# A change to a kernel

A Trainium2 kernel in raw Bass. Each change is traced through the code before it is run; then its result is given, and at the end why.

## The inputs

The reference program's inputs, by name, type and shape:

~~~text
x: float32 [8, 112, 512]
ctx_2048: float32 [8, 375, 512]
mask_BxSx4224_bf0: bool [8, 112, 1056]
L0_xattn_wq: float32 [512, 512]
L0_xattn_wk: float32 [512, 512]
L0_xattn_wv: float32 [512, 512]
L0_xattn_wo: float32 [512, 512]
L0_ffn_gate_weight: float32 [8, 512]
L0_ffn_gate_up_proj: float32 [8, 2048, 512]
L0_ffn_down_proj: float32 [8, 512, 1024]
~~~

## The kernel

This version passes the check below. Parts that the changes do not touch are left out, as marked.

~~~python
import concourse.bass as bass
from concourse import mybir
from contextlib import ExitStack
F32 = mybir.dt.float32
F32R = mybir.dt.float32r
BF16 = mybir.dt.bfloat16
I32 = mybir.dt.int32
U32 = mybir.dt.uint32
ACT = mybir.ActivationFunctionType
ALU = mybir.AluOpType
AX = mybir.AxisListType
NB = 8
S = 112
D = 512
KT = D // 128
C = 375
NEW = 0
CTX = S
KEYS = S + C
KP = KEYS + 1
CROWS = [128, 128, C - 256]
NE = 8
I = 1024
IT = I // 128
# ... lines 25 to 32 stand in the diff
EPS = 1e-5
PAIRS = NB // 2
ZW = 1028
UW = 2 * D + D
def build_kernel(nc, x, ctxt, wq, wk, wv, wo, gate_w, units, out):
    slots = nc.dram_tensor("slots", (ROWS, RW), F32, kind="Internal").ap()
    stack = ExitStack()
    with stack:
        def sem(name):
            return stack.enter_context(nc.semaphore(name))
        def pb(name):
            return stack.enter_context(nc.psum_tensor(name, [128, 512], F32))
        top = [(nc.sbuf_base + 63) // 64 * 64]
        def at(name, shape, dt, offset):
            return nc.alloc_sbuf_tensor_at(name, shape, dt, offset=offset)
        def size(shape, dt):
# ... lines 49 to 52 left out
        def sb(name, shape, dt):
            offset = top[0]
            top[0] += size(shape, dt)
            return at(name, shape, dt, offset)
        ident = sb("ident", [128, 128], F32)
        zero = sb("zero", [128, ZW], F32)
# ... lines 59 to 61 left out
        ebase = sb("ebase", [S, NE], F32)
        padid = sb("padid", [128, 2], F32)
        half = sb("half", [128, 8], F32)
        minus = sb("minus", [S, 1], F32)
        iotai = sb("iotai", [128, 24], I32)
        w_all = sb("w_all", [S, NB, 2], F32)
        row_all = sb("row_all", [S, NB, 2], I32)
# ... lines 69 to 72 left out
        aspare = sb("aspare", [1, 1], F32)
# ... lines 74 to 76 left out
        mr_all = sb("mr_all", [S, NB, 2], F32)
        ve_all = sb("ve_all", [S, NB], F32)
        mr = sb("mr", [S, 2, 2], F32)
        st2 = sb("st2", [S, 2, 6], F32)
        mv2 = sb("mv2", [S, 2, 2], F32)
        ve2 = sb("ve2", [S, 2, 1], F32)
        rs2 = sb("rs2", [S, 2, 1], F32)
        mx = sb("mx", [S, 2, 1], F32)
        nm = sb("nm", [S, 2, 1], F32)
        esum = sb("esum", [S, 2, 1], F32)
        rinv = sb("rinv", [S, 2, 1], F32)
        lgs = sb("lgs", [S, 2, 8], F32)
        mx8 = sb("mx8", [S, 2, 8], F32)
        ix8 = sb("ix8", [S, 2, 8], U32)
        ixf = sb("ixf", [S, 2, 2], F32)
        mask = sb("mask", [S, 2, 2, 8], F32)
# ... lines 93 to 102 stand in the diff
        dl = sb("dl", [S, 2, 1], F32)
        el = sb("el", [S, 2, 1], F32)
        el1 = sb("el1", [S, 2, 1], F32)
        wts = sb("wts", [S, 2, 2], F32)
        idx = [[sb(f"idx{a}{s}", [S, 1], I32) for s in range(2)] for a in range(2)]
        gwT = sb("gwT", [128, KT, NE], F32)
        o_xn2 = top[0]
        xn2_all = sb("xn2_all", [S, NB, D], F32)
        xr = [sb(f"xr{a}", [S, 2, RW], F32) for a in range(2)]
        o_w = top[0]
        wTh = [None] * 4
        wTl = [None] * 4
        for n in range(4):
            wTh[n] = sb(f"wTh{n}", [128, KT, D], F32R)
            wTl[n] = sb(f"wTl{n}", [128, KT, D], F32R)
        wnat = [at(f"wnat{n}", [128, KT, D], F32, o_xn2 + n * KT * D * 4) for n in range(2)]
        o_x = top[0]
        x_all = sb("x_all", [S, NB, D], F32)
# ... lines 121 to 151 left out
        GU = 8
# ... lines 153 to 155 left out
        hs = [at(f"hs{n}", [128, CAP], F32, o_s + 8256 + n * 1024) for n in range(2)]
        hf = [at(f"hf{n}", [128, CAP], F32, o_s + 10304 + n * 1024) for n in range(2)]
# ... lines 158 to 161 left out
        eh = [at(f"eh{n}", [128, KT, CAP], F32R, o_x + n * 8192) for n in range(2)]
        el_ = [at(f"el_{n}", [128, KT, CAP], F32R, o_x + n * 8192 + 4096) for n in range(2)]
        ys = at("ys", [128, 2, D], F32, o_e)
        hh = [at(f"hh{n}", [128, CAP], F32R, o_e + 4096 + n * 1024) for n in range(2)]
        hl = [at(f"hl{n}", [128, CAP], F32R, o_e + 6144 + n * 1024) for n in range(2)]
        T = [pb(f"T{n}") for n in range(3)]
        PJ = [pb(f"PJ{n}") for n in range(2)]
        SC = [pb(f"SC{n}") for n in range(2)]
        R = pb("R")
# ... lines 171 to 180 left out
        const_step = sem("const_step")
# ... lines 182 to 184 left out
        x_T, x_hi, x_lo = sem("x_T"), sem("x_hi"), sem("x_lo")
        pj, pj_hi, pj_lo = sem("pj"), sem("pj_hi"), sem("pj_lo")
        c_T, c_hi, c_lo = sem("c_T"), sem("c_hi"), sem("c_lo")
        v_hi, v_lo = sem("v_hi"), sem("v_lo")
        vn_mm, vn_hi, vn_lo = sem("vn_mm"), sem("vn_hi"), sem("vn_lo")
        scores, negmax, expd, sum_inv = sem("scores"), sem("negmax"), sem("expd"), sem("sum_inv")
        a_T, a_hi, a_lo = sem("a_T"), sem("a_hi"), sem("a_lo")
        attn, attn_out = sem("attn"), sem("attn_out")
        o_T, o_hi, o_lo = sem("o_T"), sem("o_hi"), sem("o_lo")
        wo_mm, x2_ok = sem("wo_mm"), sem("x2_ok")
        x2_stat, x2_rstd, x2_norm, x2_copy = sem("x2_stat"), sem("x2_rstd"), sem("x2_norm"), sem("x2_copy")
        x2_T, x2_Tok = sem("x2_T"), sem("x2_Tok")
        logits, masked, prefix, rows_ok = sem("logits"), sem("masked"), sem("prefix"), sem("rows_ok")
        gap_ready, gap_exp = sem("gap_ready"), sem("gap_exp")
        total, most_ok = sem("total"), sem("most_ok")
        vchain = sem("vchain")
# ... lines 201 to 208 stand in the diff
            for k in range(n):
                if within is not None and k == n // 2:
                    within()
                first = start and k == 0
                end = stop and k == n - 1
                nc.tensor.matmul(o, lh(k), rh(k), start=first, stop=False)
                nc.tensor.matmul(o, lh(k), rl(k), start=False, stop=False)
                last = nc.tensor.matmul(o, ll(k), rh(k), start=False, stop=end)
            return last
        def transposes(bank, blocks, rows=None):
            last = None
            for col, src, p, f in blocks:
                last = nc.tensor.transpose(bank[0:f, col:col + p], src, ident[0:p, 0:p])
            return last
        W0 = [T[0], T[1], T[2], SC[0]]
        def pe_w_rows(n, k, bank, rs):
# ... lines 225 to 252 left out
        def pe_scores(pe, a):
            hl_matmul(SC[a][0:S, 0:KP], lambda k: qTh[:, k, a * S:a * S + S], lambda k: qTl[:, k, a * S:a * S + S],
# ... lines 255 to 278 left out
        def pe_wo(pe, g, a, bank, within=None):
# ... lines 280 to 286 left out
        def pe_logits(pe, g, a, bank=R):
# ... lines 288 to 291 left out
            last.then_inc(logits, 1)
        def pe_prefix(pe, g, a):
            pe.wait_ge(masked, g + 1)
            o = R[0:S, 16 + 8 * a:24 + 8 * a]
            nc.tensor.matmul(o, tri[:, :], mboth[:, a, :], start=True, stop=False)
            nc.tensor.matmul(o, ones[:, :], msum[:, 1 - a, :], start=False, stop=True).then_inc(prefix, 1)
        u_in = [sem(f"u_in{n}") for n in range(NG)]
        xe_in = [sem(f"xe_in{n}") for n in range(2)]
        u_hi, u_lo = sem("u_hi"), sem("u_lo")
        e_T, e_hi, e_lo = sem("e_T"), sem("e_hi"), sem("e_lo")
        gu_mm, silu_ok, h_ok = sem("gu_mm"), sem("silu_ok"), sem("h_ok")
        y_mm, y_ok, yidx_ok = sem("y_mm"), sem("y_ok"), sem("yidx_ok")
        y_added, y_free = sem("y_added"), sem("y_free")
        o_zero, o_scat = sem("o_zero"), sem("o_scat")
        UB = 2 * IT
        LG = GU - 2
# ... lines 308 to 313 stand in the diff
            if u % IT == 0:
                pe.wait_ge(e_lo, 2 * (2 * it + e) + 2)
            wh, wl = uh[u % GU], ul[u % GU]
            for w in range(2):
                last = hl_matmul(PJ[u % 2][:, w * CAP:(w + 1) * CAP],
                                 lambda k: wh[:, w * D + 128 * k:w * D + 128 * k + 128],
                                 lambda k: wl[:, w * D + 128 * k:w * D + 128 * k + 128],
                                 lambda k: eh[e][:, k, :], lambda k: el_[e][:, k, :], KT)
            last.then_inc(gu_mm, 1)
        def pe_down(pe, it, u):
            i = u % IT
            pe.wait_ge(h_ok, it * UB + u + 1)
            if u == IT:
                pe.wait_ge(y_ok, 4 * it + 2)
# ... lines 328 to 334 stand in the diff
                last = nc.tensor.matmul(o, hl[b][:, s], wh, start=False, stop=i == IT - 1)
# ... lines 336 to 344 stand in the diff
                    if t == 0:
# ... lines 346 to 354 stand in the diff
            pe.wait_ge(wq_half, 16)
            for k in range(KT):
                pe_w_rows(0, k, W0[k], (0, 1))
            pe.wait_ge(w_in[0], 16)
            for k in range(KT):
                pe_w_rows(0, k, W0[k], (2, 3)).then_inc(w_T, 1)
            pe_xT(pe, 0, 0, SC[1])
            pe_xT(pe, 1, 1, R)
            pe.wait_ge(w_lo, 4)
            pe.wait_ge(x_lo, 2)
            pe_proj(pe, 0, 0, PJ[0])
            for k in range(KT):
                pe_w(pe, 1, k, W0[k])
            pe_proj(pe, 0, 1, PJ[1])
            pe.wait_ge(w_lo, 5)
            pe_w(pe, 2, 0, W0[0])
# ... lines 371 to 383 left out
            pe_cT(pe, 0, 0, 0, T[0])
            pe_w(pe, 3, 0, SC[1])
            pe.wait_ge(w_lo, 10)
            pe_cT(pe, 0, 0, 1, T[1])
            pe.wait_ge(w_lo, 11)
            pe_cT(pe, 0, 0, 2, T[2])
            pe.wait_ge(c_lo, 1)
            pe_cT(pe, 0, 0, 3, T[0])
# ... lines 392 to 397 left out
            pe_w(pe, 3, 2, SC[1])
            pe.wait_ge(ctx_in[1], 32)
            pe.wait_ge(c_lo, 2)
            pe_cT(pe, 1, 1, 0, T[1])
            pe.wait_ge(c_lo, 3)
            pe_cT(pe, 1, 1, 1, T[2])
# ... lines 404 to 408 left out
            pe_cT(pe, 1, 1, 2, T[0])
            pe.wait_ge(w_lo, 16)
            pe.wait_ge(c_lo, 5)
            pe_cT(pe, 1, 1, 3, T[1])
            def body(p, more):
# ... lines 414 to 416 left out
                pe_aT(pe, A, 0, T[0])
                pe.wait_ge(c_lo, 4 * B + 4)
                pe_scores(pe, 1)
                pe_attn(pe, A, 0, PJ[0], 2, lambda: pe_aT(pe, B, 1, T[1]))
                if more:
                    pe_xT(pe, NA, 0, T[2])
                    pe_xT(pe, NA + 1, 1, T[0])
                pe_attn(pe, B, 1, PJ[1], 0, lambda: pe_oT(pe, A, SC[0]))
                pe_wo(pe, A, 0, PJ[0], lambda: pe_oT(pe, B, SC[1]))
# ... lines 426 to 430 left out
                pe_x2T(pe, A, 0, T[1])
# ... lines 432 to 435 left out
                pe_x2T(pe, B, 1, T[2])
# ... lines 437 to 441 left out
                if more:
                    pe.wait_ge(ctx_in[0], 32 * p + 64)
                    pe_cT(pe, NA, 0, 0, T[0])
                    pe_cT(pe, NA, 0, 1, T[1])
                    pe.wait_ge(pj_lo, 4 * p + 6)
                    pe_proj(pe, p + 1, 3, PJ[1])
                    pe_cT(pe, NA, 0, 2, T[2])
                    pe.wait_ge(c_lo, 4 * NA + 1)
                    pe_cT(pe, NA, 0, 3, T[0])
                pe_prefix(pe, B, 1)
                if more:
# ... lines 453 to 455 left out
                    pe.wait_ge(c_lo, 4 * NA + 2)
                    pe_cT(pe, NA + 1, 1, 0, T[1])
                    pe.wait_ge(c_lo, 4 * NA + 3)
                    pe_cT(pe, NA + 1, 1, 1, T[2])
                    pe.wait_ge(pj_lo, 4 * p + 8)
                    pe.wait_ge(c_lo, 4 * NA + 4)
                    pe_scores(pe, 0)
                    pe_cT(pe, NA + 1, 1, 2, T[0])
                    pe.wait_ge(c_lo, 4 * NA + 5)
                    pe_cT(pe, NA + 1, 1, 3, T[1])
            with pe.Fori(0, PAIRS - 1) as p:
                body(p, True)
            body(PAIRS - 1, False)
            pe.wait_ge(rows_ok, NB)
            nc.tensor.matmul(PJ[0][0:S, 0:8], ones[:, :], msum[:, 1, :], start=True, stop=True).then_inc(total, 1)
            pe.wait_ge(xe_in[0], 16)
# ... lines 472 to 477 stand in the diff
            longest = pe.value_load(mosti[0:1, 0:1], min_val=0, max_val=TOK)
            with pe.If(longest > CAP):
                pe.wait_ge(y_ok, 2 * NE)
# ... lines 481 to 486 stand in the diff
        @block.scalar
        def _(act):
            def copy(o, i, s, n=1):
                nc.scalar.activation(o, i, ACT.Copy).then_inc(s, n)
            def hi_w(n, k, bank):
                act.wait_ge(w_T, 4 * n + k + 1)
                copy(wTh[n][:, k, :], bank[:, :], w_hi)
            def hi_x(g, a, bank):
                act.wait_ge(x_T, g + 1)
                copy(xTh[:, :, a * S:a * S + S], bank[:, 0:KT * S].rearrange("p (k t) -> p k t", k=KT), x_hi)
            def hi_pj(n, c, bank):
                act.wait_ge(pj, n)
                v = bank[:, 0:4 * S].rearrange("p (m t) -> p m t", m=2)
                m = 2 * (c % 2)
                if c < 2:
                    copy(qTh[:, m:m + 2, :], v, pj_hi)
                else:
                    copy(kTh[:, m:m + 2, :, 0:S], v.rearrange("p m (a t) -> p m a t", a=2), pj_hi)
            def hi_c(g, a, k):
                act.wait_ge(c_T, 4 * g + k + 1)
                copy(kTh[:, k, a, CTX:KEYS], T[(k + a) % 3][:, 0:C], c_hi)
# ... lines 508 to 514 left out
            def do_exp(g, a):
                act.wait_ge(negmax, g + 1)
                nc.scalar.activation(ex[a][:, 0:KEYS], SC[a][0:S, 0:KEYS], ACT.Exp, bias=nm[:, a, :],
# ... lines 518 to 521 left out
            def do_o(g, a, bank):
                act.wait_ge(attn, g + 1)
                act.wait_ge(sum_inv, g + 1)
                nc.scalar.activation(on[:, :], bank[0:S, :], ACT.Copy, scale=rinv[:, a, :]).then_inc(attn_out, 1)
# ... lines 526 to 540 left out
            hi_x(0, 0, SC[1])
# ... lines 542 to 553 left out
            hi_w(3, 0, SC[1])
# ... lines 555 to 559 left out
            hi_w(3, 2, SC[1])
# ... lines 561 to 566 left out
            def body(p, more):
# ... lines 568 to 570 left out
                hi_a(A, 0, T[0])
                do_exp(B, 1)
                hi_a(B, 1, T[1])
                do_o(A, 0, PJ[0])
                if more:
                    hi_x(NA, 0, T[2])
                    hi_x(NA + 1, 1, T[0])
                hi_o(A, 0, SC[0])
                do_o(B, 1, PJ[1])
                hi_o(B, 1, SC[1])
# ... lines 581 to 583 left out
                x2T_out(A, T[1])
# ... lines 585 to 588 left out
                x2T_out(B, T[2])
# ... lines 590 to 598 left out
                gap(B, 1)
                if more:
                    hi_v(0, p + 2)
                    hi_vn(NA, 0, PJ[0])
                    hi_c(NA + 1, 1, 0)
                    hi_c(NA + 1, 1, 1)
                    hi_v(1, p + 2)
                    hi_c(NA + 1, 1, 2)
                    hi_c(NA + 1, 1, 3)
            def hi_u(it, u):
                act.wait_ge(u_in[u % NG], 16 * (it * (UB // NG) + u // NG + 1))
                copy(uh[u % GU][:, :], ng[u % NG][:, :], u_hi)
            def hi_e(n, e, t, bank):
                act.wait_ge(e_T, n)
                copy(eh[e][:, :, 128 * t:128 * t + 128], bank[:, :].rearrange("p (k s) -> p k s", k=KT), e_hi)
            def y_out(it, e):
# ... lines 615 to 635 stand in the diff
            for u in range(NG):
                hi_u(0, u)
            hi_e(1, 0, 0, R)
# ... lines 639 to 644 stand in the diff
            act.wait_ge(most_ok, 1)
            longest = act.value_load(mosti[0:1, 0:1], min_val=0, max_val=TOK)
            with act.If(longest > CAP):
                for u in range(LG):
# ... lines 649 to 654 stand in the diff
        @block.vector
        def _(dve):
            v = nc.vector
            def lo(o, psum, hi, s):
                v.tensor_tensor(o, psum, hi.bitcast(F32), ALU.subtract).then_inc(s, 1)
            chain = [0, 0]
            def link(ins, plain=False):
                ins.then_inc(vchain, 1)
                chain[1] += 1
                dve.wait_ge(vchain, chain[0] + chain[1])
                if plain:
                    met()
            def met():
                v.memset(spare[0:1, 0:1], 0.0)
            def lo_w(n, k, bank):
                dve.wait_ge(w_hi, 4 * n + k + 1)
                lo(wTl[n][:, k, :], bank[:, :], wTh[n][:, k, :], w_lo)
            def stat_x(g, n, part):
                for b in range(g, g + n):
                    link(v.bn_stats(st[:, b % 2, :], x_all[:, b, :]), plain=True)
                    link(v.bn_aggr(mr_all[:, b, :], st[:, b % 2, :]))
                if part:
                    v.tensor_scalar(ve_all[:, part[0]:part[1]], mr_all[:, part[0]:part[1], 1], EPS, None, ALU.add)\
                        .then_inc(x_stat, 1)
            def norm_x(g, powers):
                dve.wait_ge(x_rstd, powers)
                link(v.tensor_copy(mr[:, :, :], mr_all[:, bass.ds(g, 2), :]))
                for a in range(2):
                    v.tensor_scalar(xn[a][:, :], x_all[:, g + a, :], mr[:, a, 0:1], mr[:, a, 1:2],
                                    ALU.subtract, ALU.mult).then_inc(x_norm, 1)
# ... lines 685 to 697 left out
            def lo_c(g, a, k):
                dve.wait_ge(c_hi, 4 * g + k + 1)
                lo(kTl[:, k, a, CTX:KEYS], T[(k + a) % 3][:, 0:C], kTh[:, k, a, CTX:KEYS], c_lo)
# ... lines 701 to 703 left out
            def do_max(g, a):
                dve.wait_ge(scores, g + 1)
                link(v.reduce_max(mx[:, a, :], SC[a][0:S, 0:KEYS], AX.X))
                v.tensor_scalar(nm[:, a, :], mx[:, a, :], -SCALE, None, ALU.mult).then_inc(negmax, 1)
# ... lines 708 to 716 left out
            def x2_stats(g, a, bank):
                dve.wait_ge(wo_mm, g + 1)
                v.tensor_tensor(x_all[:, g, :], bank[0:S, :], x_all[:, g, :], ALU.add).then_inc(x2_ok, 1)
                dve.wait_ge(x2_ok, g + 1)
                met()
                link(v.bn_stats(st2[:, a, :], x_all[:, g, :]), plain=True)
                link(v.bn_aggr(mv2[:, a, :], st2[:, a, :]))
                v.tensor_scalar(ve2[:, a, :], mv2[:, a, 1:2], EPS, None, ALU.add).then_inc(x2_stat, 1)
            def x2_norms(g, a, used):
                dve.wait_ge(x2_rstd, g + 1)
                dve.wait_ge(row_free[a], used)
                v.tensor_scalar(xr[a][:, 0, 0:D], x_all[:, g, :], mv2[:, a, 0:1], rs2[:, a, :],
                                ALU.subtract, ALU.mult).then_inc(x2_norm, 1)
            def topk(g, a, bank=R):
                dve.wait_ge(logits, g + 1)
                if a and bank is R:
                    dve.wait_ge(prefix, g)
                    v.tensor_copy(pos[:, 0, :], R[0:S, 16:24])
                link(v.tensor_copy(lgs[:, a, :], bank[0:S, 8 * a:8 * a + 8]), plain=True)
                link(v.max(mx8[:, a, :], lgs[:, a, :]), plain=True)
                link(v.max_index(ix8[:, a, :], mx8[:, a, :], lgs[:, a, :]))
                link(v.tensor_copy(ixf[:, a, :], ix8[:, a, 0:2]))
                v.tensor_scalar(mask[:, a, 0, :], iota8[:, :], ixf[:, a, 0:1], None, ALU.is_equal)
                link(v.tensor_scalar(mask[:, a, 1, :], iota8[:, :], ixf[:, a, 1:2], None, ALU.is_equal))
                v.tensor_tensor(mboth[:, a, :], mask[:, a, 0, :], mask[:, a, 1, :], ALU.add).then_inc(masked, 1)
                v.tensor_tensor(dl[:, a, :], mx8[:, a, 1:2], mx8[:, a, 0:1], ALU.subtract).then_inc(gap_ready, 1)
                dve.wait_ge(masked, g + 1)
                link(v.tensor_tensor(msum[:, a, :], msum[:, 1 - a, :], mboth[:, a, :], ALU.add))
            def rows(g, a):
# ... lines 746 to 757 stand in the diff
                v.tensor_copy(idx[a][0][:, :], rowf[:, a, 0:1])
                v.tensor_copy(idx[a][1][:, :], rowf[:, a, 1:2])
                v.tensor_copy(row_all[:, g, :], rowf[:, a, :]).then_inc(rows_ok, 1)
            dve.wait_ge(const_ready, 3)
            dve.wait_ge(x_in[0], 16)
            stat_x(0, 2, (0, 2))
            norm_x(0, 1)
            for k in range(KT):
                lo_w(0, k, W0[k])
            lo_x(0, 0, SC[1])
            lo_x(1, 1, R)
            lo_pj(1, 0, PJ[0])
            for k in range(KT):
                lo_w(1, k, W0[k])
            lo_pj(2, 1, PJ[1])
            lo_w(2, 0, W0[0])
# ... lines 774 to 783 left out
            lo_w(3, 0, SC[1])
# ... lines 785 to 789 left out
            lo_w(3, 2, SC[1])
# ... lines 791 to 796 left out
            stat_x(6, 2, (2, NB))
            def body(p, more):
# ... lines 799 to 801 left out
                lo_a(A, 0, T[0])
# ... lines 803 to 805 left out
                lo_a(B, 1, T[1])
                inv(B, 1)
                if more:
                    lo_x(NA, 0, T[2])
                    lo_x(NA + 1, 1, T[0])
                lo_o(A, 0, SC[0])
                lo_o(B, 1, SC[1])
# ... lines 813 to 836 left out
                else:
                    topk(A, 0)
                    dve.wait_ge(prefix, NB - 1)
                    link(v.tensor_copy(pos[:, 0, :], R[0:S, 16:24]))
# ... lines 841 to 843 left out
            def lo_u(it, u):
                dve.wait_ge(u_hi, it * UB + u + 1)
# ... lines 846 to 850 left out
            def experts(it, more=True):
                for u in range(UB):
                    e, i = u // IT, u % IT
                    b = u % 2
                    if i == 4:
                        link(v.scalar_tensor_tensor(yidt[:, e, :], xe[e][:, :, D + 1], 0.0, padid[:, :],
                                                    ALU.is_equal, ALU.mult))
                        v.scalar_tensor_tensor(yidx[:, e, :], xe[e][:, :, D + 1], -1.0, yidt[:, e, :],
                                               ALU.add, ALU.add).then_inc(yidx_ok, 1)
                    dve.wait_ge(silu_ok, it * UB + u + 1)
                    link(v.tensor_tensor(hf[b][:, :], PJ[b][:, CAP:2 * CAP], hs[b][:, :], ALU.mult))
                    link(v.tensor_copy(hh[b][:, :], hf[b][:, :]))
                    v.tensor_tensor(hl[b][:, :], hf[b][:, :], hh[b][:, :].bitcast(F32), ALU.subtract)\
                        .then_inc(h_ok, 1)
                    if more or u + LG < UB:
                        lo_u(it, u + LG)
                    if (i == 3 or i == 6) and (more or e == 0):
                        lo_e(2 * (2 * it + e + 1) + 1 + i // 6, (e + 1) % 2, i // 6, R)
            def looped(first, last, f):
                before = chain[0] + chain[1]
                per = LINKS[f.__name__]
                with dve.Fori(first, last) as p:
                    chain[0], chain[1] = before + (p - first) * per, 0
# ... lines 874 to 885 stand in the diff
            lo_e(2, 0, 1, SC[0])
            for u in range(NG, LG):
                lo_u(0, u)
            dve.wait_ge(most_ok, 1)
            looped(0, NE // 2 - 1, experts)
            experts(NE // 2 - 1, False)
            longest = dve.value_load(mosti[0:1, 0:1], min_val=0, max_val=TOK)
            with dve.If(longest > CAP):
                for u in range(LG):
                    lo_u(NE // 2, u)
                lo_e(2 * NE + 1, 0, 0, R)
                lo_e(2 * NE + 2, 0, 1, SC[0])
                looped(NE // 2, ROUNDS * NE // 2 - 1, experts)
                experts(ROUNDS * NE // 2 - 1, False)
        @block.gpsimd
        def _(pool):
            g_ = nc.gpsimd
            g_.memset(ident[:, :], 0.0).then_inc(const_step, 1)
            pool.wait_ge(const_step, 1)
            g_.affine_select(out=ident[:, :], in_=ident[:, :], compare_op=ALU.not_equal, fill=1.0, base=0,
                             pattern=[[-1, 128]], channel_multiplier=1).then_inc(const_ready, 1)
            g_.memset(half[:, :], -0.5).then_inc(const_step, 1)
            g_.memset(minus[:, :], -1.0).then_inc(const_step, 1)
            g_.memset(zero[:, :], 0.0).then_inc(const_step, 1)
            for a in range(2):
                g_.memset(kTh[:, :, a, KEYS:KP].bitcast(F32), 0.0).then_inc(const_step, 1)
                g_.memset(kTl[:, :, a, KEYS:KP].bitcast(F32), 0.0).then_inc(const_step, 1)
                g_.memset(ex[a][:, KEYS:512], 0.0).then_inc(const_step, 1)
            g_.memset(ones[:, :], 1.0).then_inc(const_step, 1)
# ... lines 915 to 921 stand in the diff
            pool.wait_ge(const_step, 17)
            g_.affine_select(out=tri[:, :], in_=tri[:, :], compare_op=ALU.is_gt, fill=0.0, base=0,
                             pattern=[[1, S]], channel_multiplier=-1).then_inc(const_step, 1)
            g_.tensor_copy(iota8[:, :], iotai[0:S, 0:8]).then_inc(const_step, 1)
            g_.tensor_copy(ebase[:, :], iotai[0:S, 8:16]).then_inc(const_step, 1)
            g_.tensor_copy(padid[:, :], iotai[:, 16:18]).then_inc(const_step, 1)
            g_.tensor_copy(xr[0][:, :, D + 1], iotai[0:S, 18:20]).then_inc(const_step, 1)
            g_.tensor_scalar(xr[1][:, :, D + 1], iotai[0:S, 18:20], float(S), None, ALU.add).then_inc(const_step, 1)
            pool.wait_ge(const_step, 23)
            flag = [0]
            def signal(s, n=1):
                g_.memset(flags[0:1, flag[0]:flag[0] + 1], 0.0).then_inc(s, n)
                flag[0] += 1
            signal(row_free[0])
            signal(row_free[1])
            signal(y_free)
            signal(const_ready, 2)
            def power(o, i, ready, n, done):
                pool.wait_ge(ready, n)
                g_.tensor_tensor(o, i, half[0:S, 0:1], ALU.pow).then_inc(done, 1)
            def lo_v(g, a):
                pool.wait_ge(c_T, 4 * g + 4)
                for j, n in enumerate(CROWS):
                    pool.wait_ge(v_hi, 3 * g + j + 1)
                    g_.tensor_tensor(vl[a][0:n, j, :], cn[a][0:n, j, :], vh[a][0:n, j, :].bitcast(F32),
                                     ALU.subtract).then_inc(v_lo, 1)
            def weights(g, a):
                pool.wait_ge(gap_exp, g + 1)
                g_.tensor_scalar(el1[:, a, :], el[:, a, :], 1.0, None, ALU.add).then_inc(wchain, 1)
                pool.wait_ge(wchain, 6 * g + 1)
                g_.tensor_tensor(wts[:, a, 0:1], el1[:, a, :], minus[:, :], ALU.pow).then_inc(wchain, 1)
                pool.wait_ge(wchain, 6 * g + 2)
                g_.tensor_tensor(wts[:, a, 1:2], el[:, a, :], wts[:, a, 0:1], ALU.mult).then_inc(wchain, 1)
                g_.tensor_scalar(xr[a][:, :, D + 1], xr[a][:, :, D + 1], 2.0 * S, None, ALU.add).then_inc(wchain, 1)
                pool.wait_ge(wchain, 6 * g + 4)
                g_.tensor_copy(w_all[:, g, :], wts[:, a, :]).then_inc(wchain, 1)
                g_.tensor_copy(xr[a][:, :, D], wts[:, a, :]).then_inc(wchain, 1)
            def scatter(g, a):
                pool.wait_ge(wchain, 6 * g + 6)
                pool.wait_ge(rows_ok, g + 1)
                pool.wait_ge(x2_copy, 2 * g + 2)
                for s in range(2):
                    pool.indirect_dma_start(slots[:, :], bass.IndirectOffsetOnAxis(idx[a][s][:, :], 0),
                                            xr[a][:, s, :], None).then_inc(scattered[a], 16)
            def powers(a, b, n):
                pool.wait_ge(x_stat, n)
                g_.tensor_tensor(mr_all[:, a:b, 1], ve_all[:, a:b], half[0:S, 0:b - a], ALU.pow).then_inc(x_rstd, 1)
# ... lines 969 to 971 left out
            powers(2, NB, 2)
            pool.wait_ge(zeroed, 16 * ZN)
            def body(p, more):
# ... lines 975 to 992 left out
            for p in range(PAIRS):
                body(p, p < PAIRS - 1)
            def add_y(n, e):
                pool.wait_ge(yidx_ok, n + 1)
                for t in range(2):
                    pool.wait_ge(y_ok, 2 * n + 1 + t)
                    pool.indirect_dma_start(out[:, :], bass.IndirectOffsetOnAxis(yidx[:, e, t:t + 1], 0),
                                            ys[:, t, :], None, compute_op=ALU.add).then_inc(y_added, 16)
                pool.wait_ge(y_added, 32 * n + 32)
                signal(y_free)
            pool.wait_ge(x2_out, 16 * NB + 16 * 2)
# ... lines 1004 to 1007 left out
            with pool.If(longest > CAP):
                pool.wait_ge(o_zero, 16 * ZF)
                for a in range(2):
                    g_.tensor_scalar(xr[0][:, a, D + 1:D + 2], xr[0][:, a, D + 1:D + 2], -float(TOK), None, ALU.add)\
                        .then_inc(pchain, 1)
                for g in range(NB):
# ... lines 1014 to 1016 left out
                    for s in range(2):
                        g_.tensor_copy(xr[0][:, s, 0:D], xn2_all[:, g, :]).then_inc(pchain, 1)
                        g_.tensor_copy(idx[0][s][:, :], row_all[:, g, s:s + 1]).then_inc(pchain, 1)
                        g_.tensor_scalar(xr[0][:, s, D + 1:D + 2], xr[0][:, s, D + 1:D + 2], float(2 * S if g == 0 else S),
                                         None, ALU.add).then_inc(pchain, 1)
                    g_.tensor_copy(xr[0][:, :, D], w_all[:, g, :]).then_inc(pchain, 1)
                    pool.wait_ge(pchain, 9 + 7 * g)
                    for s in range(2):
                        pool.indirect_dma_start(slots[:, :], bass.IndirectOffsetOnAxis(idx[0][s][:, :], 0),
                                                xr[0][:, s, :], None).then_inc(o_scat, 16)
                for n in range(NE, ROUNDS * NE):
                    add_y(n, n % 2)
        @block.sync
        def _(sp):
# ... lines 1031 to 1034 left out
            def load_ctx(g, a):
                sp.dma_start(cn[a][:, 0:2, :], ctxt[g, 0:256, :].rearrange("(j p) d -> p j d", p=128))\
                    .then_inc(ctx_in[a], 16)
                sp.dma_start(cn[a][0:CROWS[2], 2, :], ctxt[g, 256:C, :]).then_inc(ctx_in[a], 16)
            wqv = wq.rearrange("(r p) d -> p r d", p=128)
            sp.dma_start(x_all[:, 0:2, :], xv[:, 0:2, :]).then_inc(x_in[0], 16)
            sp.dma_start(wnat[0][:, 0:2, :], wqv[:, 0:2, :]).then_inc(wq_half, 16)
            sp.dma_start(wnat[0][:, 2:KT, :], wqv[:, 2:KT, :]).then_inc(w_in[0], 16)
            load_w(1)
            sp.dma_start(gwn[:, :], gate_w).then_inc(gw_in, 16)
            load_ctx(0, 0)
            sp.wait_ge(w_T, 4)
            load_w(2)
            sp.dma_start(x_all[:, 2:NB, :], xv[:, 2:NB, :]).then_inc(x_in[1], 16)
            load_ctx(1, 1)
            sp.wait_ge(w_T, 8)
# ... lines 1051 to 1057 stand in the diff
                sp.dma_start(out[bass.ds(g * S, S), :], x_all[:, g, :]).then_inc(x2_out, 16)
            with sp.Fori(0, PAIRS - 1) as p:
                sp.wait_ge(attn, 2 * p + 1)
                load_ctx(2 * p + 2, 0)
                sp.wait_ge(attn, 2 * p + 2)
                load_ctx(2 * p + 3, 1)
                store_x2(2 * p)
                store_x2(2 * p + 1)
            def load_u(e, i, n):
                sp.dma_start(ng[n][:, :], units[e, i, :, :]).then_inc(u_in[n], 16)
            sp.wait_ge(pj, 4 * PAIRS)
            for n in range(NG):
                load_u(0, n, n)
            store_x2(NB - 2)
# ... lines 1072 to 1080 stand in the diff
                    sp.wait_ge(u_lo, it * UB + u + 1)
                    load_u((u + NG) // IT, (u + NG) % IT, u % NG)
            sp.wait_ge(x2_out, 16 * NB + 16 * 2)
# ... lines 1084 to 1115 stand in the diff
                load_ahead(NE // 2, range(LG))
# ... lines 1117 to 1130 stand in the diff
def kernel(**inputs):
    import numpy as _np
    import concourse.bacc as _bacc
    from concourse import mybir as _mybir
    from concourse.bass_utils import run_bass_kernel_spmd as _run
    gu = _np.asarray(inputs["L0_ffn_gate_up_proj"]).reshape(NE, 2, IT, 128, KT, 128)
    dn = _np.asarray(inputs["L0_ffn_down_proj"]).reshape(NE, D, IT, 128)
    laid = dict(inputs)
    laid["units"] = _np.concatenate([gu.transpose(0, 2, 5, 1, 4, 3).reshape(NE, IT, 128, 2 * D),
                                     dn.transpose(0, 2, 3, 1)], axis=3)
    nc = _bacc.Bacc("TRN2", target_bir_lowering=False, num_devices=1)
    arrays, args = {}, []
    for name in _INS:
        a = _np.ascontiguousarray(laid[name])
        arrays[f"in_{name}"] = a
        args.append(nc.dram_tensor(f"in_{name}", a.shape, _mybir.dt.from_np(a.dtype), kind="ExternalInput").ap())
# ... lines 1147 to 1149 left out
    return r.results[0]["out"][0:TOK].reshape(NB, S, D)
~~~

## The check

Each version is built for the chip and then run in the instruction-level simulator with its race detector on. The run must end, and the outputs must be finite and agree with the reference within bounds. A version can fail by a data race, a semaphore race, a deadlock, NaN or inf, wrong values, a read of memory that it has not written, or a refusal by the build. The simulator fills memory that was never written with NaN and refuses most reads of bytes that still belong to an earlier tile.

## Change 1, to the kernel above

~~~diff
--- before.py
+++ after.py
@@ -25,8 +25,8 @@
 CAP = 256
 ROUNDS = 4
 RW = D + 2
-RROWS = NE * CAP
-ROWS = ROUNDS * RROWS
+ER = ROUNDS * CAP
+ROWS = NE * ER
 TOK = NB * S
 OUTR = TOK + CAP
 SCALE = float(D) ** -0.5
@@ -93,10 +93,6 @@
         mboth = sb("mboth", [S, 2, 8], BF16)
         msum = sb("msum", [S, 2, 8], BF16)
         pos = sb("pos", [S, 2, 8], F32)
-        rr = sb("rr", [S, 2, 8], F32)
-        rr2 = sb("rr2", [S, 2, 8], F32)
-        rr3 = sb("rr3", [S, 2, 8], F32)
-        rb = sb("rb", [S, 2, 8], F32)
         row8 = sb("row8", [S, 2, 8], F32)
         junk = sb("junk", [S, 2, 2, 8], F32)
         rowf = sb("rowf", [S, 2, 2], F32)
@@ -201,8 +197,8 @@
         wchain = sem("wchain")
         pchain = sem("pchain")
         ZR = 2
-        ZN = RROWS // (128 * ZR)
-        ZF = (ROWS - RROWS) // (128 * ZR)
+        ZN = NE
+        ZF = NE * (ROUNDS - 1)
         block = stack.enter_context(nc.Block())
         def hl_matmul(o, lh, ll, rh, rl, n, start=True, stop=True, within=None):
             last = None
@@ -308,6 +304,7 @@
         def pe_eT(e, t, bank):
             transposes(bank, [(128 * k, xe[e][:, t, 128 * k:128 * k + 128], 128, 128)
                               for k in range(KT)]).then_inc(e_T, 1)
+        YB = [[SC[0], SC[1]], [T[0], T[1]]]
         def pe_gu(pe, it, u):
             e = u // IT
             pe.wait_ge(u_lo, it * UB + u + 1)
@@ -328,7 +325,7 @@
             b = u % 2
             wh, wl = uh[u % GU][:, 2 * D:UW], ul[u % GU][:, 2 * D:UW]
             for t in range(2):
-                o = SC[t][:, :]
+                o = YB[u // IT][t][:, :]
                 s = slice(128 * t, 128 * t + 128)
                 nc.tensor.matmul(o, hh[b][:, s], wh, start=i == 0, stop=False)
                 nc.tensor.matmul(o, hh[b][:, s], wl, start=False, stop=False)
@@ -336,9 +333,12 @@
                 if i == IT - 1:
                     last.then_inc(y_mm, 1)
         def pe_experts(pe, it, more=True):
-            for u in range(UB):
+            for u in range(1, UB + 1):
                 e, i = u // IT, u % IT
-                pe_gu(pe, it, u)
+                if u < UB:
+                    pe_gu(pe, it, u)
+                elif more:
+                    pe_gu(pe, it + 1, 0)
                 if (i == 3 or i == 6) and (more or e == 0):
                     t = i // 6
                     nxt = 2 * it + e + 1
@@ -346,9 +346,7 @@
                         pe.wait_ge(xe_in[(e + 1) % 2], 16 * (it + e + 1))
                     pe.wait_ge(e_lo, 2 * nxt + t)
                     pe_eT((e + 1) % 2, t, R)
-                if u:
-                    pe_down(pe, it, u - 1)
-            pe_down(pe, it, UB - 1)
+                pe_down(pe, it, u - 1)
         @block.tensor
         def _(pe):
             pe.wait_ge(const_ready, 1)
@@ -472,6 +470,7 @@
             pe_eT(0, 0, R)
             pe_eT(0, 1, SC[0])
             pe.wait_ge(most_ok, 1)
+            pe_gu(pe, 0, 0)
             with pe.Fori(0, NE // 2 - 1) as j:
                 pe_experts(pe, j)
             pe_experts(pe, NE // 2 - 1, more=False)
@@ -481,6 +480,7 @@
                 pe.wait_ge(xe_in[0], 16 * (NE // 2 + 1))
                 pe_eT(0, 0, R)
                 pe_eT(0, 1, SC[0])
+                pe_gu(pe, NE // 2, 0)
                 with pe.Fori(NE // 2, ROUNDS * NE // 2 - 1) as j:
                     pe_experts(pe, j)
                 pe_experts(pe, ROUNDS * NE // 2 - 1, more=False)
@@ -615,21 +615,25 @@
                 act.wait_ge(y_free, 2 * it + e + 1)
                 for t in range(2):
                     act.wait_ge(y_mm, 2 * (2 * it + e) + 1 + t)
-                    nc.scalar.activation(ys[:, t, :], SC[t][:, :], ACT.Copy,
+                    nc.scalar.activation(ys[:, t, :], YB[e][t][:, :], ACT.Copy,
                                          scale=xe[e][:, t, D:D + 1]).then_inc(y_ok, 1)
+            def silu(it, u):
+                act.wait_ge(gu_mm, it * UB + u + 1)
+                nc.scalar.activation(hs[u % 2][:, :], PJ[u % 2][:, 0:CAP], ACT.Silu).then_inc(silu_ok, 1)
             def experts(it, more=True):
-                nc.scalar.activation(aspare[0:1, 0:1], half[0:1, 0:1], ACT.Silu)
-                for u in range(UB):
+                for u in range(1, UB + 1):
                     e, i = u // IT, u % IT
-                    act.wait_ge(gu_mm, it * UB + u + 1)
-                    nc.scalar.activation(hs[u % 2][:, :], PJ[u % 2][:, 0:CAP], ACT.Silu).then_inc(silu_ok, 1)
-                    if more or u + LG < UB:
-                        hi_u(it, u + LG)
+                    if u < UB:
+                        silu(it, u)
+                        if more or u + LG < UB:
+                            hi_u(it, u + LG)
+                    elif more:
+                        silu(it + 1, 0)
+                        hi_u(it + 1, LG)
                     if (i == 3 or i == 6) and (more or e == 0):
                         hi_e(2 * (2 * it + e + 1) + 1 + i // 6, (e + 1) % 2, i // 6, R)
-                    if i == 0 and e == 1:
-                        y_out(it, 0)
-                y_out(it, 1)
+                    if i == 0:
+                        y_out(it, e - 1)
             with act.Fori(0, PAIRS - 1) as p:
                 body(p, True)
             body(PAIRS - 1, False)
@@ -639,6 +643,9 @@
             hi_e(2, 0, 1, SC[0])
             for u in range(NG, LG):
                 hi_u(0, u)
+            nc.scalar.activation(aspare[0:1, 0:1], half[0:1, 0:1], ACT.Silu)
+            silu(0, 0)
+            hi_u(0, LG)
             with act.Fori(0, NE // 2 - 1) as j:
                 experts(j)
             experts(NE // 2 - 1, more=False)
@@ -649,6 +656,8 @@
                     hi_u(NE // 2, u)
                 hi_e(2 * NE + 1, 0, 0, R)
                 hi_e(2 * NE + 2, 0, 1, SC[0])
+                silu(NE // 2, 0)
+                hi_u(NE // 2, LG)
                 with act.Fori(NE // 2, ROUNDS * NE // 2 - 1) as j:
                     experts(j)
                 experts(ROUNDS * NE // 2 - 1, more=False)
@@ -746,12 +755,7 @@
                 if a:
                     dve.wait_ge(prefix, g + 1)
                     link(v.tensor_copy(pos[:, 1, :], R[0:S, 24:32]))
-                v.tensor_tensor(rb[:, a, :], pos[:, a, :], ebase[:, :], ALU.add)
-                link(v.tensor_scalar(rr[:, a, :], pos[:, a, :], float(CAP), None, ALU.is_ge))
-                link(v.scalar_tensor_tensor(rr2[:, a, :], pos[:, a, :], 2.0 * CAP, rr[:, a, :], ALU.is_ge, ALU.add))
-                link(v.scalar_tensor_tensor(rr3[:, a, :], pos[:, a, :], 3.0 * CAP, rr2[:, a, :], ALU.is_ge, ALU.add))
-                link(v.scalar_tensor_tensor(row8[:, a, :], rr3[:, a, :], float(RROWS - CAP), rb[:, a, :],
-                                            ALU.mult, ALU.add))
+                link(v.tensor_tensor(row8[:, a, :], pos[:, a, :], ebase[:, :], ALU.add))
                 v.tensor_tensor(junk[:, a, 0, :], row8[:, a, :], mask[:, a, 0, :], ALU.mult)
                 link(v.tensor_tensor(junk[:, a, 1, :], row8[:, a, :], mask[:, a, 1, :], ALU.mult))
                 link(v.reduce_sum(rowf[:, a, :], junk[:, a, :, :], AX.X))
@@ -874,12 +878,13 @@
                     f(p, True)
                     assert chain[1] == per, (f.__name__, chain[1])
                 chain[0], chain[1] = before + (last - first) * per, 0
-            LINKS = {"body": 32, "experts": 34}
+            LINKS = {"body": 26, "experts": 34}
             looped(0, PAIRS - 1, body)
             body(PAIRS - 1, False)
             dve.wait_ge(total, 1)
             link(v.reduce_max(most[:, 0:1], PJ[0][0:S, 0:8], AX.X))
             v.tensor_copy(mosti[:, 0:1], most[:, 0:1]).then_inc(most_ok, 1)
+            dve.wait_ge(wchain, 6 * NB)
             for u in range(NG):
                 lo_u(0, u)
             lo_e(1, 0, 0, R)
@@ -915,7 +920,7 @@
             g_.memset(tri[:, :], 1.0).then_inc(const_step, 1)
             g_.memset(msum[:, 1, :], 0.0).then_inc(const_step, 1)
             g_.iota(iotai[0:S, 0:8], pattern=[[1, 8]], base=0, channel_multiplier=0).then_inc(const_step, 1)
-            g_.iota(iotai[0:S, 8:16], pattern=[[CAP, 8]], base=0, channel_multiplier=0).then_inc(const_step, 1)
+            g_.iota(iotai[0:S, 8:16], pattern=[[ER, 8]], base=0, channel_multiplier=0).then_inc(const_step, 1)
             g_.iota(iotai[:, 16:18], pattern=[[128, 2]], base=TOK + 1, channel_multiplier=1).then_inc(const_step, 1)
             g_.iota(iotai[0:S, 18:20], pattern=[[0, 2]], base=1 - 2 * S, channel_multiplier=1)\
                 .then_inc(const_step, 1)
@@ -1051,7 +1056,7 @@
             load_w(3)
             sp.wait_ge(const_step, 4)
             for n in range(ZN):
-                sp.dma_start(slots[256 * n:256 * n + 256, :].rearrange("(p r) w -> p (r w)", p=128),
+                sp.dma_start(slots[ER * n:ER * n + CAP, :].rearrange("(p r) w -> p (r w)", p=128),
                              zero[:, :]).then_inc(zeroed, 16)
             def store_x2(g):
                 sp.wait_ge(x2_ok, g + 1)
@@ -1072,9 +1077,9 @@
             store_x2(NB - 1)
             for n in range(2):
                 sp.dma_start(out[TOK + 128 * n:TOK + 128 * n + 128, :], zero[:, 0:D]).then_inc(x2_out, 16)
-            def load_xe(n, par):
+            def load_xe(row, par):
                 sp.dma_start(xe[par][:, :, :],
-                             slots[bass.ds(n * CAP, CAP), :].rearrange("(t p) w -> p t w", p=128))\
+                             slots[bass.ds(row, CAP), :].rearrange("(t p) w -> p t w", p=128))\
                     .then_inc(xe_in[par], 16)
             def load_ahead(it, us):
                 for u in us:
@@ -1084,32 +1089,39 @@
             for a in range(2):
                 sp.wait_ge(scattered[a], 32 * PAIRS)
             load_xe(0, 0)
-            load_xe(1, 1)
+            load_xe(ER, 1)
             load_ahead(0, range(LG))
-            def experts(it, e0, e2, more=True):
+            def experts(it, e0, e2, row2=0, more=True):
+                ys_done, ids_first, ids_done = 4 * it + 4, 2 * it + 1, 2 * it + 2
+                if not isinstance(it, int):
+                    ids_done = sp.snap(sp.to_reg(ids_done))
+                    ids_first = sp.snap(sp.to_reg(ids_first))
+                row2 = row2 if isinstance(row2, int) else sp.snap(row2)
+                row3 = row2 + ER if isinstance(row2, int) else sp.snap(row2 + ER)
                 for u in range(UB):
                     if u == IT + 1 and more:
                         sp.wait_ge(y_ok, 4 * it + 2)
-                        sp.wait_ge(yidx_ok, 2 * it + 1)
-                        load_xe(2 * it + 2, 0)
+                        sp.wait_ge(yidx_ok, ids_first)
+                        load_xe(row2, 0)
                     uu = u + LG + NG
                     if more or uu < UB:
                         sp.wait_ge(u_lo, it * UB + u + LG + 1)
                         load_u(e0 + uu // IT if uu < UB else e2 + uu // IT - 2, uu % IT, uu % NG)
                 if more:
-                    sp.wait_ge(y_ok, 4 * it + 4)
-                    sp.wait_ge(yidx_ok, 2 * it + 2)
-                    load_xe(2 * it + 3, 1)
+                    sp.wait_ge(y_ok, ys_done)
+                    sp.wait_ge(yidx_ok, ids_done)
+                    load_xe(row3, 1)
             with sp.Fori(0, NE // 2 - 1) as j:
-                experts(j, 2 * j, 2 * j + 2)
+                experts(j, 2 * j, 2 * j + 2, 2 * ER * j + 2 * ER)
             experts(NE // 2 - 1, NE - 2, 0, more=False)
             sp.wait_ge(most_ok, 1)
             longest = sp.value_load(mosti[0:1, 0:1], min_val=0, max_val=TOK)
             with sp.If(longest > CAP):
-                for n in range(ZF):
-                    r = RROWS + 128 * ZR * n
-                    sp.dma_start(slots[r:r + 128 * ZR, :].rearrange("(p r) w -> p (r w)", p=128), zero[:, :])\
-                        .then_inc(o_zero, 16)
+                for n in range(NE):
+                    for r in range(1, ROUNDS):
+                        at_row = ER * n + CAP * r
+                        sp.dma_start(slots[at_row:at_row + CAP, :].rearrange("(p r) w -> p (r w)", p=128), zero[:, :])\
+                            .then_inc(o_zero, 16)
                 sp.wait_ge(u_lo, NE * IT)
                 for n in range(NG):
                     load_u(0, n, n)
@@ -1117,14 +1129,14 @@
                 sp.wait_ge(o_scat, 32 * NB)
                 sp.wait_ge(y_ok, 2 * NE)
                 sp.wait_ge(yidx_ok, NE)
-                load_xe(NE, 0)
-                load_xe(NE + 1, 1)
+                load_xe(CAP, 0)
+                load_xe(ER + CAP, 1)
                 def first_bodies(r):
                     with sp.Fori(0, NE // 2 - 1) as j:
-                        experts(r * (NE // 2) + j, 2 * j, 2 * j + 2)
+                        experts(r * (NE // 2) + j, 2 * j, 2 * j + 2, 2 * ER * j + 2 * ER + r * CAP)
                 with sp.Fori(1, ROUNDS - 1) as r:
                     first_bodies(r)
-                    experts(r * (NE // 2) + NE // 2 - 1, NE - 2, 0)
+                    experts(r * (NE // 2) + NE // 2 - 1, NE - 2, 0, r * CAP + CAP)
                 first_bodies(ROUNDS - 1)
                 experts(ROUNDS * (NE // 2) - 1, NE - 2, 0, more=False)
 _INS = ["x", "ctx_2048", "L0_xattn_wq", "L0_xattn_wk", "L0_xattn_wv", "L0_xattn_wo", "L0_ffn_gate_weight", "units"]
~~~

### Trace

1. Hunks in order.
- Constants: `ER = ROUNDS * CAP` = 1024, `ROWS = NE * ER` = 8192. `RROWS` goes.
- SBUF: `rr`, `rr2`, `rr3`, `rb` go.
- `ZN = NE` = 8, `ZF = NE * (ROUNDS - 1)` = 24 (DRAM `slots`).
- `YB`: expert parity 0 uses SC[0], SC[1]; parity 1 uses T[0], T[1]. `pe_down` and `y_out` follow it.
- `pe_experts`: u runs 1..16, with gu of the next body's unit 0 before down of unit 15. gu(0,0) and gu(4,0) become prologues.
- ACT `experts`: same skew with `silu` and `hi_u`; `y_out(it, e - 1)`; the Silu preload moves.
- DVE `rows`: one add. `LINKS` body is 26. New wait `wchain >= 6 * NB`.
- Pool: iota step is `ER`.
- SP: zeroing rows, `load_xe` by row, snapped values, overflow zeroing and loads.

2. Slot layout. Row = 1024e + pos, with pos at most 895, so experts do not overlap and the largest row is below 8192. fp32 holds these exactly. First-phase zeroing is 8 DMAs of 256 rows: 2 rows x 514 = 1028 = `ZW`. `zeroed` still reaches 16 x 8. The old count was 2048/256 = 8, the same. Overflow zeroing is 8 x 3 = 24 DMAs, and `o_zero` reaches 16*24, as pool waits.

3. Could a first-phase scatter of pos >= 256 collide with the overflow zeroing? SP issues those zeros after its own `sp.wait_ge(scattered[a], 32 * PAIRS)`, and pool scatters again only after `o_zero`. That is ordered. First-phase loads read only the zeroed first 256 rows of each expert, so no unwritten DRAM is read.

4. Load rows. The prologue loads 0 and 1024. j=0 gives row2 2048, row3 3072; j=2 gives 6144, 7168. Overflow starts at 256 and 1280; r=1, j=0 gives 2304 and 3328. The end of round 1 passes `r * CAP + CAP` = 512, expert 0 of round 2. In r=3, j=2, row3 is 4096+2048+768+1024 = 7936, and +256 = 8192, exactly the end. `more=False` uses no row. The row values computed from loop counters are snapped before use; how `to_reg` and `snap` carry bounds is not printed, so nothing is rested on it.

5. DVE chain. Old `rows` linked rr, rr2, rr3, row8; new links row8 only. That is 3 fewer per call and two calls per body: 32 - 6 = 26, matching. `row8` is linked before both `junk` reads. For a=1 `pos` is linked just before; for a=0 it was copied in `topk` with linked instructions after it, or linked in the final body. `ebase` is ready by the `const_ready` wait. No printed line still uses the removed names.

6. Does the new `wchain` wait hang? `weights` increments 6 times per g, 48 in all. It depends on `gap_exp`, set by ACT from `gap_ready`, which DVE signalled in the bodies. DVE has left the bodies by then, so nothing earlier waits on the later DVE work. Pool's body calls are left out, but `scatter` requires `6 * g + 6` for every g and SP requires all scatters. It closes.

7. PJ reuse under the skew. gu(u) writes PJ[u%2], last held by u-2. PE order is down(u-2), gu(u), down(u-1). down(u-2) waits `h_ok` for u-2, and DVE's `hf` and ACT's silu reads precede that. At the boundary, gu(it+1,0) comes after down(14), which waits `it*16+15`; PJ[0] of unit 14 is read. gu(0,0) follows `pe.wait_ge(most_ok, 1)`, so the `total` read of PJ[0] is over.

8. uh/ul reuse. `hi_u(it, u+6)` writes the slot of u-2. It follows silu(u), which waits gu_mm(u). The Trainium skill's TensorE page says matmuls complete in program order, so down(u-2) is over. At the boundary, `hi_u(it+1, LG)` writes slot 6, last unit 14; down(14) precedes gu(it+1,0). DVE's `lo_u` at unit 0 waits `silu_ok` it*16+17, which gives the same order. hs[0] and hh[0] close likewise through gu_mm.

9. Output banks. SC for parity 0: the first down after the prologue follows gu(0,0), which waits `e_lo >= 2`, hence the SC[0] transposes were read. down(it,8) waits `y_ok >= 4it+2`, so y_out(it,0) has read SC long before down(it+1,0). T for parity 1: down(it+1,8) waits 4it+6, which includes y_out(it,1)'s 4it+4.
First T use at it=0, u=8: waiting `y_ok >= 2` puts it after all ACT body reads of T, and `h_ok >= 9` after all DVE body reads. y_out(it,1) reads T while PE starts SC for the next body: different banks, as the PSUM page requires.

10. Is there a cycle at the boundary? gu(it+1,0) needs u_lo of unit 16, done by DVE at u=10, and `e_lo >= 4it+6`, whose eT calls run at u=11 and 14. xe[0] for them is loaded by SP at its u=9 after `y_ok >= 4it+2` and `yidx_ok >= 2it+1`, met by y_out at ACT u=8 and DVE u=4. ACT then runs silu(it+1,0), hi_u of unit 22, y_out(it,1). Unit 22 is loaded at SP trip 16-NG, before SP's wait on `ys_done`; its wait needs u_lo through at most unit 21, and hi_u for 21 runs at ACT u=15. `range(NG, LG)` fits this though NG itself is left out. y_out(it,1) needs down(15), whose h_ok(15) needs silu(15), already issued. No cycle.

11. Waits for xe[1]. eT at it+1, u=3 waits `xe_in[1]`, loaded after y_out(it,1), which ACT runs before silu(it+1,1). PE needs nothing from the load until u=3. The WAR is held by `y_ok >= 4it+4` and `yidx_ok >= 2it+2`.

12. `ys` and `yidx`. y_out(it,1) waits `y_free >= 2it+2`, signalled after add n=2it. DVE rewrites yidx[:,0] at (it+1, u=4), after silu_ok of unit 3, which follows that y_out on ACT. For parity 1, silu after y_out(it+1,0) plays the same role by u=12. Both ordered.

13. Endings and the overflow prologue. With more=False, u=16 runs only down(15) and y_out(3,1); the last u_hi index is 15. Then gu(4,0) needs u_lo 65 and e_lo 18: 64 + first of six, 16 + 2. ACT does hi_u 0..5, two hi_e, silu, hi_u 6; DVE does the matching lo_u and lo_e. Counts agree with e_T 17 and 18. DVE's experts stay at 34 links, since `experts` there is unchanged.

14. The riskiest access is the first write of T[0], T[1] and its reuse; `pe.wait_ge(y_ok, 4 * it + 2)` at u == IT closes both. The skewed gu(it+1,0) is closed by down(14)'s `h_ok`. What remains is the register handling in SP's `experts` and the left-out overlays. No fault was found, so a pass is forecast.

Verdict before the run: it passes the check (chance of passing: 83 in 100).

### Result

The version passed the check.

## Why change 1 passed

A near version failed with a data race:

~~~text
PsumBankConflict: PSUM bank conflict (core 0): PE WRITE(SC0) and the earlier Activation READ(SC0) both use PSUM bank 5, partitions 0-31, and nothing orders them: the earlier instruction is Activation instruction #218 and engine PE is only synchronized with Activation instructions through #216.
Prior Instruction I-3683 : ACT Activation wait:S[y_mm]>=R[Activation_tmp_3550] out=[dt.float32@ys_175_set:[[1024, 128], [1, 512]]] in=[dt.float32@SC0_set:[[512, 128], [1, 512]], 0, dt.float32@xe1_150_set+512:[[1028, 128], [1, 1]], 0] func=ActivationFunctionType.Copy  update:S[y_ok]++1
[cut]
~~~

From that version to this one:

~~~diff
--- before.py
+++ after.py
@@ -305,4 +305,5 @@
             transposes(bank, [(128 * k, xe[e][:, t, 128 * k:128 * k + 128], 128, 128)
                               for k in range(KT)]).then_inc(e_T, 1)
+        YB = [[SC[0], SC[1]], [T[0], T[1]]]
         def pe_gu(pe, it, u):
             e = u // IT
@@ -325,5 +326,5 @@
             wh, wl = uh[u % GU][:, 2 * D:UW], ul[u % GU][:, 2 * D:UW]
             for t in range(2):
-                o = SC[t][:, :]
+                o = YB[u // IT][t][:, :]
                 s = slice(128 * t, 128 * t + 128)
                 nc.tensor.matmul(o, hh[b][:, s], wh, start=i == 0, stop=False)
@@ -615,5 +616,5 @@
                 for t in range(2):
                     act.wait_ge(y_mm, 2 * (2 * it + e) + 1 + t)
-                    nc.scalar.activation(ys[:, t, :], SC[t][:, :], ACT.Copy,
+                    nc.scalar.activation(ys[:, t, :], YB[e][t][:, :], ACT.Copy,
                                          scale=xe[e][:, t, D:D + 1]).then_inc(y_ok, 1)
             def silu(it, u):
@@ -1092,5 +1093,8 @@
             load_ahead(0, range(LG))
             def experts(it, e0, e2, row2=0, more=True):
-                ys_done, ids_done = sp.snap(4 * it + 4), sp.snap(2 * it + 2)
+                ys_done, ids_first, ids_done = 4 * it + 4, 2 * it + 1, 2 * it + 2
+                if not isinstance(it, int):
+                    ids_done = sp.snap(sp.to_reg(ids_done))
+                    ids_first = sp.snap(sp.to_reg(ids_first))
                 row2 = row2 if isinstance(row2, int) else sp.snap(row2)
                 row3 = row2 + ER if isinstance(row2, int) else sp.snap(row2 + ER)
@@ -1098,5 +1102,5 @@
                     if u == IT + 1 and more:
                         sp.wait_ge(y_ok, 4 * it + 2)
-                        sp.wait_ge(yidx_ok, 2 * it + 1)
+                        sp.wait_ge(yidx_ok, ids_first)
                         load_xe(row2, 0)
                     uu = u + LG + NG
~~~

The easiest place to break is the body boundary. On ACT, u = 16 issues `silu(it + 1, 0)`, `hi_u(it + 1, LG)`, then `y_out(it, 1)`. So PE's `h_ok` wait for unit 0 of the next body does not cover that `y_out`. `pe_down` waits on `y_ok` only `if u == IT`, never at unit 0.

`YB = [[SC[0], SC[1]], [T[0], T[1]]]` keeps it right: `y_out(it, 1)` reads T while `pe_down(it + 1, 0)` writes SC. SC was drained before `pe.wait_ge(y_ok, 4 * it + 2)` passed. T is next written after a wait for 4it+6, above the 4it+4 that `y_out(it, 1)` ends on.

In the near version both parities used `SC[t]`. Its message shows ACT reading SC0 with a scale from xe1, that is `y_out` for e = 1, t = 0. "Only through #216" with #218 unordered fits silu, `hi_u`, `y_out` in a row; the PE write is likely `pe_down(it + 1, 0)`. Before the change, `y_out(it, 1)` preceded the next body's silu on ACT, so `h_ok` covered it.

The rule, from message and PSUM page: two engines may not touch one bank and quadrant unordered. The near version's register edits do not bear on this.

On a chip. No chip run of this version is shown, and a pass in the simulator leaves that open.

The trace in hindsight. The forecast was right. Step 9 decided it: "different banks", with the `y_ok` counts 4it+2, 4it+4 and 4it+6, which recount correctly. Step 6 leans on pool body calls that are left out, step 10 on an NG that is left out, and step 14 leaves the overlays and register handling open. The pass settles for the simulator that the build accepts the snapped values and that the run finds no race on the path it took. Whether the overflow branch was entered is not shown.

To carry over. When a software skew moves the next iteration's first producer step ahead of the previous drain of a PSUM bank, check whether the semaphore that guarded the bank still covers that drain, or whether the two iterations now use separate banks.
